# A change to a kernel

A Trainium2 kernel in raw Bass. Each change is traced through the code before it is run; then its result is given, and at the end why.

## The inputs

From the reference program:

~~~python
kernel_name = 'mk_flamingo_gated_d1_seqx_r4_dd8f09'
~~~

The reference program's inputs, by name, type and shape:

~~~text
x: float32 [8, 256, 256]
ctx_1024: float32 [8, 120, 256]
g_xattn: float32 [1]
g_ffn: float32 [1]
L0_xattn_Wq: float32 [256, 16, 16]
L0_xattn_Wk: float32 [256, 4, 16]
L0_xattn_Wv: float32 [256, 4, 16]
L0_xattn_Wo: float32 [16, 256]
L0_ffn_gate_w: float32 [8, 256]
L0_ffn_gate_up_proj: float32 [8, 2048, 256]
L0_ffn_down_proj: float32 [8, 256, 1024]
~~~

## The kernel

This version passes the check below. Parts that the changes do not touch are left out, as marked.

~~~python
from contextlib import ExitStack
import numpy as np
import concourse.bass as bass
from concourse import mybir
F32 = mybir.dt.float32
F32R = mybir.dt.float32r
BF16 = mybir.dt.bfloat16
I32 = mybir.dt.int32
U32 = mybir.dt.uint32
ALU = mybir.AluOpType
ACT = mybir.ActivationFunctionType
AX = mybir.AxisListType
P = 128
B, S, D = 8, 256, 256
A = 120
KVH, GROUPS, HD = 4, 4, 16
E, I = 8, 1024
T = B * S
NT = T // P
TB = S // P
KC = D // P
HR = 2 * HD
EPS = 1e-5
NBLK = (2 * T + E * (P - 1)) // P
NCOL = NBLK + 5
# ... lines 26 to 30 left out
DN = (I // P) * D
RING = 4
# ... lines 33 to 35 left out
assert DN == PIECE
CAP = T + P
SLOTS = E * CAP // P
META = E
XW = D + E + 2
RSTD, SHIFT = E, E + 1
# ... lines 42 to 48 stand in the diff
NS = len(SETS)
OT_AT = TB * OW
RANK_AT = KVH * A
# ... lines 52 to 58 stand in the diff
    at = 0
    for name, n in (("ident", P), ("kcos", A), ("ksin", A), ("rope", S), ("before", P), ("prio", E),
                    ("base", E), ("limits", E * NT), ("earlier", E * E), ("blocks", NCOL),
                    ("first", E), ("alone", E), ("second", E), ("place", P), ("begin", SLOTS + 1), ("token", NT),
                    ("filler", 1)):
        CONSTS[name] = (at, at + n)
        at += n
    return at
NCONST = _const_columns()
NKV = 2 * KC * P + KC * KVH * HD + KC * E + 2
NWQ = KC * GROUPS * P
def build_program(nc, x_d, xT_d, ctx_d, kvw_d, wq_d, wo_d, woT_d, gu_d, dn_d, const_d, out_d):
    rows_d = nc.dram_tensor("rows_scratch", (T + P, XW), F32, kind="Internal").ap()
    ctx = ExitStack()
    with ctx:
        def sb(name, shape, dt=F32):
            return ctx.enter_context(nc.sbuf_tensor(name, shape, dt))
        def sem(name):
            return ctx.enter_context(nc.semaphore(name))
# ... lines 78 to 87 left out
        area = sb("area", [P, KC * B * A])
        ctxT = area[:, :].rearrange("p (k n) -> p k n", k=KC)
        route = sb("route", [P, 4 * A])
# ... lines 91 to 114 left out
        pick = route[:, 0:2 * NT * E].rearrange("p (t k e) -> p t k e", k=2, e=E)
        prod, wpart = (route[:, a:a + 4 * TB * E].rearrange("p (t k e) -> p t k e", k=2, e=E)
                       for a in (2 * NT * E, 2 * NT * E + 4 * TB * E))
        gaps = sb("gaps", [P, NT, 2])
        odds = sb("odds", [P, NT, 2])
# ... lines 120 to 125 left out
        slot_i = sb("slot_i", [P, 2, NT, 2], I32)
        slot_f = sb("slot_f", [P, 2, NT, 2])
        slot, place = slot_f[:, 0, :, :], slot_f[:, 1, :, :]
        value = sb("value", [P, NT, 2])
        token_at = sb("token_at", [P, SLOTS], I32)
        index_in = sb("index_in", [P, RING], I32)
# ... lines 132 to 135 left out
        endblk = sb("endblk", [P, E])
# ... lines 137 to 141 left out
        last_block = sb("last_block", [P, 1], I32)
        count_area = area[:, 0:E * NT]
        by_block = area[:, E * NT:E * NT + NCOL * E].rearrange("p (s e) -> p s e", e=E)
        by_base = area[:, E * NT + NCOL * E:E * NT + 2 * NCOL * E].rearrange("p (s e) -> p s e", e=E)
        by_piece = area[:, E * NT + 2 * NCOL * E:E * NT + 4 * NCOL * E].rearrange("p (n s e) -> p n s e", n=2, e=E)
        wraw = sb("wraw", [P, GU + DN])
        gu = sb("gu", [P, 2, 2, GU], F32R)
        dn = sb("dn", [P, 2, 2, DN], F32R)
        early = gu[:, 1, :, :].rearrange("p q n -> p (q n)").bitcast(F32)
        kbd = early[:, 0:B * KVH * A].rearrange("p (b h a) -> p b h a", b=B, h=KVH)
        krot = early[:, B * KVH * A:B * (KVH + 1) * A].rearrange("p (b a) -> p b a", b=B)
# ... lines 153 to 164 stand in the diff
        at += 2 * XW
        meta = late[:, at:at + KEEP * META]
        at += KEEP * META
        xs = late[:, at:at + D]
        at += D
        y = late[:, at:at + RING * D].rearrange("p (r d) -> p r d", r=RING)
        at += RING * D
        silu = late[:, at:at + I].rearrange("p (q n) -> p q n", q=2)
        at += I
        h = late[:, at:at + I].rearrange("p (q n) -> p q n", q=2)
        assert at + I <= KC * T
        xT = sb("xT", [P, 2, 2, KC, P], F32R)
        hT = sb("hT", [P, 2, 2, JH * P], F32R)
        misc = ctx.enter_context(nc.psum_tensor("misc", [P, 512], F32))
        qbank = ctx.enter_context(nc.psum_tensor("qbank", [P, 512], F32))
        sc = ctx.enter_context(nc.psum_tensor("sc", [P, TB, 512], F32))
        pT = ctx.enter_context(nc.psum_tensor("pT", [P, TB, 512], F32))
        att = ctx.enter_context(nc.psum_tensor("att", [P, TB, 512], F32))
        bank = [misc[:, :], qbank[:, :]] + [sc[:, i, :] for i in range(TB)] + [pT[:, i, :] for i in range(TB)] + [att[:, i, :] for i in range(TB)]
# ... lines 184 to 187 left out
        inv_ps = att[:, 0, INV_AT:INV_AT + SLOTS + 1]
        rank_ps = sc[:, 0, RANK_AT:RANK_AT + 4 * E].rearrange("p (t e) -> p t e", e=E)
        def c(name, n=P):
            a, b = CONSTS[name]
            return const[0:n, a:b]
        ident = c("ident")
        const_in, masks_in, wkv_in, wq_in, wo_in, woT_in = (
            sem(n) for n in ("const_in", "masks_in", "wkv_in", "wq_in", "wo_in", "woT_in"))
        ctx_in = [sem(f"ctx_in{g}") for g in range(3)]
        xT_in = [sem(f"xT_in{g}") for g in range(4)]
        x_in = [sem(f"x_in{b}") for b in range(B)]
        dve_step, pool_step, fills = sem("dve_step"), sem("pool_step"), sem("fills")
        wq_summed, col_psum, wq_ready, gc_ready, wog_psum, wo_ready, tanh_ready = (
            sem(n) for n in ("wq_summed", "col_psum", "wq_ready", "gc_ready", "wog_psum", "wo_ready", "tanh_ready"))
        k_psum, krot_ready, kbd_ready, v_psum, v_ready = (sem(n) for n in ("k_psum", "krot_ready", "kbd_ready", "v_psum", "v_ready"))
        moments1, moments2, rs_ready, rstd2_ready = (
            sem(n) for n in ("moments1", "moments2", "rs_ready", "rstd2_ready"))
        q_psum, qrot_ready, s_psum, shift_ready, exp_done = (
            sem(n) for n in ("q_psum", "qrot_ready", "s_psum", "shift_ready", "exp_done"))
        pT_psum, pT_copied, o_psum, on_ready, oT_psum, oT_ready, att_psum, top_done, x2_ready = (
            sem(n) for n in ("pT_psum", "pT_copied", "o_psum", "on_ready", "oT_psum", "oT_ready", "att_psum",
                             "top_done", "x2_ready"))
# ... lines 210 to 217 stand in the diff
        loads_ended = sem("loads_ended")
        w_in = [sem(f"w_in{p}") for p in range(3)]
        w_hi, w_lo, w_lo_first = sem("w_hi"), sem("w_lo"), sem("w_lo_first")
        x_loaded = [sem(f"x_loaded{p}") for p in range(2)]
        weights_kept, index_kept, index_settled, y_added, y_free = (
            sem(n) for n in ("weights_kept", "index_kept", "index_settled", "y_added", "y_free"))
        den_made, weight_made = sem("den_made"), sem("weight_made")
        x_staged, xT_made, xT_hi, xT_split = (sem(n) for n in ("x_staged", "xT_made", "xT_hi", "xT_split"))
        gu_made, silu_made, h_made, hT_made, hT_hi, hT_split, y_made, y_out = (
            sem(n) for n in ("gu_made", "silu_made", "h_made", "hT_made", "hT_hi", "hT_split", "y_made", "y_out"))
# ... lines 228 to 231 left out
        def dn_part(where, part, col, n):
            flat = dn[:, :, :, :].rearrange("p s q n -> p (s q n)")
            return flat[:, bass.ds(where * (2 * DN) + (part * DN + col), n)]
        def piece_of(where, part, p):
            return gu_part(where, part, p * PIECE, PIECE) if p < 2 else dn_part(where, part, 0, DN)
        def chunk_of(part, p, n):
# ... lines 238 to 243 stand in the diff
        def load_xT(eng, g):
            eng.dma_start(xT_all[:, :, SPAN * g:SPAN * (g + 1)], xT_d[:, :, SPAN * g:SPAN * (g + 1)])\
               .then_inc(xT_in[g], 16)
        def load_x(eng, b):
            eng.dma_start(x[:, TB * b:TB * b + TB, :], x_v[:, TB * b:TB * b + TB, :]).then_inc(x_in[b], 16)
        @block.sync
        def _(sp):
# ... lines 251 to 274 left out
            sp.dma_start(out_d[T:T + P, :], x_d[T:T + P, 0:D]).then_inc(zero_out, 16)
            sp.dma_start(rows_d[T:T + P, :], x_d[T:T + P, :]).then_inc(rows_filler, 16)
            out_v = out_d[0:T, :].rearrange("(t p) d -> p t d", p=P)
            rows_v = rows_d[0:T, :].rearrange("(t p) d -> p t d", p=P)
            def store_rows(g):
                a, z = TB * SETS[g][0], TB * (SETS[g][-1] + 1)
                sp.wait_ge(row_ready, g + 1)
                sp.wait_ge(rstd2_ready, z)
                sp.dma_start(rows_v[:, a:z, :], x[:, a:z, :]).then_inc(rows_out, 16)
            for b in range(B):
# ... lines 285 to 287 left out
                sp.dma_start(out_v[:, TB * b:TB * b + TB, :], x[:, TB * b:TB * b + TB, 0:D]).then_inc(out_init, 16)
# ... lines 289 to 294 left out
            sp.wait_ge(out_init, 16 * B)
            sp.wait_ge(zero_out, 16)
# ... lines 297 to 299 left out
        def _(pool):
# ... lines 301 to 306 left out
            pool.sem_inc(y_free, RING)
            pool.wait_ge(fills, 6)
            def split_low(e, p):
                pool.wait_ge(w_hi, 3 * e + (p + 1))
                where = e & 1
                nc.gpsimd.tensor_tensor(piece_of(where, 1, p), wraw[:, p * PIECE:(p + 1) * PIECE],
                                        piece_of(where, 0, p), ALU.subtract).then_inc(w_lo, 1)
            def split_low_first(p):
                pool.wait_ge(w_hi, p + 1)
                for n in range(PIECE // CHUNK):
                    nc.gpsimd.tensor_tensor(chunk_of(1, p, n), wraw[:, p * PIECE + n * CHUNK:p * PIECE + (n + 1) * CHUNK],
                                            chunk_of(0, p, n), ALU.subtract).then_inc(w_lo_first, 1)
            n_step = [0]
            def power(var, b, n, out, sig):
                tmp = vareps[:, n_step[0] % 4, 0:TB * n]
                n_step[0] += 1
                nc.gpsimd.tensor_scalar(tmp, var[:, TB * b:TB * (b + n), 1], EPS, None, ALU.add).then_inc(pool_step, 1)
                pool.wait_ge(pool_step, n_step[0])
                nc.gpsimd.tensor_tensor(out, tmp, expo[:, 0:1].broadcast_to([P, TB * n]), ALU.pow).then_inc(sig, n)
# ... lines 326 to 328 left out
            def second_norm(g):
                a, n = SETS[g][0], len(SETS[g])
# ... lines 331 to 333 left out
                pool.wait_ge(rstd2_ready, 2 * a + n)
                tmp = mean_rstd[:, g % 2, 0:TB * n]
                n_step[0] += 1
                nc.gpsimd.tensor_tensor(tmp, mv2[:, TB * a:TB * (a + n), 0], rstd, ALU.mult).then_inc(pool_step, 1)
# ... lines 338 to 352 stand in the diff
            score_scale(2, 2)
            pool.wait_ge(masks_in, 16)
            split_low_first(0)
# ... lines 356 to 364 stand in the diff
                    split_low_first(t)
# ... lines 366 to 372 stand in the diff
                nc.gpsimd.tensor_copy(into[:, i:i + 1], token_at[:, bass.ds(column(s), 1)]).then_inc(index_kept, 1)
            def gather(s, q, index):
                if not isinstance(s, int) or s >= 2:
                    pool.wait_ge(x_staged, s - 1)
                    pool.wait_ge(weights_kept, s - 1)
                pool.sem_inc(index_settled, 1)
                nc.gpsimd.indirect_dma_start(out=xg[:, q, :], out_offset=None, in_=rows_d,
                                             in_offset=bass.IndirectOffsetOnAxis(ap=index, axis=0))                  .then_inc(x_loaded[q], 16)
            def scatter(n, r, index):
                pool.wait_ge(y_out, n + 1)
                pool.sem_inc(index_settled, 1)
                nc.gpsimd.indirect_dma_start(
                    out=out_d, out_offset=bass.IndirectOffsetOnAxis(ap=index, axis=0),
                    in_=y[:, r, :], in_offset=None, compute_op=ALU.add).then_inc(y_added, 16)
# ... lines 387 to 396 left out
            def step(s, r):
                middle_piece(s)
                pool.wait_ge(index_kept, s * 2 + 4)
                here, ahead = (r + 1) % RING, (r + 2) % RING
                scatter(s - 1, r, index_out[:, r:r + 1])
                gather(s + 4, here % 2, index_in[:, here:here + 1])
                keep_index(index_out, s, here)
                keep_index(index_in, s + 5, ahead)
                end_pieces(s)
                pool.wait_ge(y_added, 16 * s)
                pool.sem_inc(y_free, 1)
            pool.wait_ge(token_at_ready, 1)
            pool.wait_ge(rows_filler, 16)
# ... lines 410 to 420 stand in the diff
            keep_index(index_in, RING, 0)
            pool.wait_ge(index_kept, 5)
            gather(RING, 0, index_in[:, 0:1])
            keep_index(index_in, RING + 1, 1)
            pool.wait_ge(zero_out, 16)
            pool.wait_ge(out_init, 16 * B)
            SURE = (FULL - 1) // RING
            with pool.Fori(0, SURE) as i:
                for u in range(RING):
                    step(i * RING + (u + 1), u)
# ... lines 431 to 442 left out
            pool.wait_ge(index_kept, last * 2 + 7)
# ... lines 444 to 447 left out
        def _(act):
# ... lines 449 to 464 left out
            def exponentials(b, j):
# ... lines 466 to 469 left out
                for hh in range(KVH):
                    ins = nc.scalar.activation(probs[:, b % 2, j, hh, :], score_ps(j)[:, hh, :], ACT.Exp,
                                               bias=shift[:, j, hh:hh + 1], scale=rs[:, t:t + 1])
                ins.then_inc(exp_done, 1)
# ... lines 474 to 484 left out
            def place_keys(g):
# ... lines 486 to 488 left out
                for hh in range(KVH):
                    rows = slice(HR * hh, HR * (hh + 1))
                    ins = nc.scalar.activation(kbd[rows, b0:b1, hh, :], krot[rows, b0:b1, :], ACT.Copy)
                ins.then_inc(kbd_ready, 1)
# ... lines 493 to 497 left out
            def second_odds(g):
                act.wait_ge(gap_ready, g + 1)
                act.wait_ge(rstd2_ready, 2 * SETS[g][0] + len(SETS[g]))
                for t in range(TB * SETS[g][0], TB * (SETS[g][-1] + 1)):
                    ins = nc.scalar.activation(odds[:, t, :], gaps[:, t, :], ACT.Exp, scale=x[:, t, D + RSTD:D + RSTD + 1])
                ins.then_inc(odds_ready, 1)
# ... lines 504 to 531 left out
            def x_high(s, par):
                act.wait_ge(xT_made, s + 1)
                nc.scalar.activation(xT[:, par, 0, :, :].rearrange("p c t -> p (c t)"), bank[7][:, 0:D],
                                     ACT.Copy).then_inc(xT_hi, 1)
            def gate(s, hf):
# ... lines 537 to 539 left out
                nc.scalar.activation(silu[:, hf, :], bank[2 * hf][:, :], ACT.Silu).then_inc(silu_made, 1)
            def h_high(s, hf):
                act.wait_ge(hT_made, 2 * s + hf + 1)
                nc.scalar.activation(hT[:, hf, 0, :], bank[4 + hf][:, :], ACT.Copy).then_inc(hT_hi, 1)
# ... lines 544 to 569 left out
            act.wait_ge(tables_ready, 1)
# ... lines 571 to 589 left out
        def _(pe):
            wka_v, wkb_v, wv_v, gw_v = (w.rearrange("p (c n) -> p c n", c=KC) for w in (wka, wkb, wv, gw))
            def project_keys(g, to_a, to_b):
# ... lines 593 to 596 left out
                for to, w in ((to_a, wka_v), (to_b, wkb_v)):
                    for k in range(KC):
                        mm = nc.tensor.matmul(to[:, 0:z - a], w[:, k, :], ctxT[:, k, a:z],
                                              start=(k == 0), stop=(k == KC - 1))
                mm.then_inc(k_psum, 1)
            def project_values(b0, b1, to):
                for b in range(b0, b1):
                    for k in range(KC):
                        mm = nc.tensor.matmul(to[:, (b - b0) * 64:(b - b0 + 1) * 64], ctxT[:, k, b * A:(b + 1) * A],
                                              wv_v[:, k, :], start=(k == 0), stop=(k == KC - 1))
                mm.then_inc(v_psum, 1)
# ... lines 608 to 610 left out
            def stay_warm(n):
                for _ in range(n):
                    nc.tensor.matmul(sc[:, 1, :], ident, const[:, 0:512], start=True, stop=True)
            def project_q(g):
# ... lines 615 to 617 left out
                for k in range(KC):
                    mm = nc.tensor.matmul(qbank[:, :], wqc[:, k, :], xT_all[:, k, SPAN * g:SPAN * (g + 1)],
                                          start=(k == 0), stop=(k == KC - 1))
                mm.then_inc(q_psum, 1)
# ... lines 622 to 629 left out
            def transpose_probs(b, j):
# ... lines 631 to 633 left out
                for hh in range(KVH):
                    mm = nc.tensor.transpose(pT[0:A, j, P * hh:P * (hh + 1)], probs[:, b % 2, j, hh, :], ident)
                mm.then_inc(pT_psum, 1)
            def mix_values(b, j):
# ... lines 638 to 640 left out
                for hh in range(KVH):
                    mm = nc.tensor.matmul(o_ps[:, j, hh, :], probsT[:, hh, P * j:P * (j + 1)], v[:, b, hh, :],
                                          start=True, stop=True)
                if j == TB - 1:
                    mm.then_inc(o_psum, 1)
            def transpose_o(b):
# ... lines 647 to 650 left out
                for j in range(TB):
                    mm = nc.tensor.transpose(misc[0:KVH * HD, OT_AT + P * j:OT_AT + P * (j + 1)],
                                             on[:, j, :, :].rearrange("p h d -> p (h d)"), ident)
                mm.then_inc(oT_psum, 1)
            def attend(b, j):
# ... lines 656 to 661 left out
                mm = nc.tensor.matmul(att[:, j, 0:D + E], oT[:, P * j:P * (j + 1)], wo[:, :], start=True, stop=True)
                if j == TB - 1:
                    mm.then_inc(att_psum, 1)
            def ranks(g):
                a, z = TB * SETS[g][0], TB * (SETS[g][-1] + 1)
                n = z - a
                wide = n + (z == NT)
                if g >= 1:
                    pe.wait_ge(slot_ready, g)
                pe.wait_ge(exp_done, TB * min(SETS[g][-1] + 3, B) - 1)
                out = rank_ps[:, 0:wide, :].rearrange("p t e -> p (t e)")
                nc.tensor.matmul(out, ones_bf[:, :], base_bf[:, :, :].broadcast_to([P, wide, E]), start=True, stop=False)
                for t in range(a):
                    nc.tensor.matmul(out, ones_bf[:, :], chosen[:, t:t + 1, :].broadcast_to([P, wide, E]),
                                     start=False, stop=False)
                pe.wait_ge(chosen_ready, g + 1)
                for t in range(a, z):
                    later = a + wide - (t + 1)
                    if later:
                        nc.tensor.matmul(rank_ps[:, t + 1 - a:wide, :].rearrange("p t e -> p (t e)"), ones_bf[:, :],
                                         chosen[:, t:t + 1, :].broadcast_to([P, later, E]), start=False, stop=False)
                nc.tensor.matmul(out, before_bf[:, :], chosen[:, a:a + wide, :].rearrange("p t e -> p (t e)"),
# ... lines 684 to 692 stand in the diff
            warm_up(12)
            pe.wait_ge(wkv_in, 16)
            project_keys(0, att[:, 0, :], att[:, 1, :])
            for k in range(KC):
                nc.tensor.matmul(misc[:, P:P + E], ones[:, :], gw_v[:, k, :], start=(k == 0), stop=(k == KC - 1))
            pe.wait_ge(wq_summed, 1)
            for k in range(KC):
                mm = nc.tensor.matmul(misc[:, 0:P], ones[:, :], wq[:, k, :], start=(k == 0), stop=(k == KC - 1))
            mm.then_inc(col_psum, 1)
# ... lines 702 to 705 left out
            for k in range(KC):
                mm = nc.tensor.matmul(misc[0:KVH * HD, WOG_AT:WOG_AT + E], woT[:, k, :], gc[:, k, :],
                                      start=(k == 0), stop=(k == KC - 1))
            mm.then_inc(wog_psum, 1)
# ... lines 710 to 713 left out
            project_values(0, B, pT[0:A, 1, :])
            project_q(1)
            pe.wait_ge(const_in, 16)
            for t in range(B + 1):
                if t + 1 < B:
# ... lines 719 to 730 stand in the diff
                    transpose_probs(t, 1)
# ... lines 732 to 738 stand in the diff
                        invert(b, group[0], group[-1])
                for j in range(TB):
                    if t >= 1:
                        attend(t - 1, j)
                    if t < B:
                        mix_values(t, j)
# ... lines 745 to 753 stand in the diff
                    pe.wait_ge(xT_split, s)
                for k in range(KC):
                    mm = nc.tensor.transpose(bank[7][:, k * P:(k + 1) * P], xs[:, k * P:(k + 1) * P], ident)
                mm.then_inc(xT_made, 1)
            def expand(s, par, hf, e):
                if hf == 0:
                    pe.wait_ge(xT_hi, s + 1)
# ... lines 761 to 764 left out
                for k in range(KC):
                    for xp, wp in ((0, 0), (0, 1), (1, 0)):
                        if hf == 0 and k == 0 and xp == 1:
                            pe.wait_ge(xT_split, s + 1)
                        for n, col in ((0, hf * HALF), (1, I + hf * HALF)):
                            mm = nc.tensor.matmul(bank[2 * hf + n][:, :], xT[:, par, xp, k, :],
                                                  gu_part(where, wp, k * 2 * I + col, HALF),
                                                  start=(k == 0 and xp == 0 and wp == 0), stop=(k == KC - 1 and xp == 1))
                mm.then_inc(gu_made, 1)
            def transpose_h(s, hf):
# ... lines 775 to 777 left out
                for j in range(JH):
                    mm = nc.tensor.transpose(bank[4 + hf][:, j * P:(j + 1) * P], h[:, hf, j * P:(j + 1) * P], ident)
                mm.then_inc(hT_made, 1)
            def contract(s, hf, e):
# ... lines 782 to 785 left out
                for j in range(JH):
                    for hp, wp in ((0, 0), (0, 1), (1, 0)):
                        mm = nc.tensor.matmul(bank[6][:, 0:D], hT[:, hf, hp, j * P:(j + 1) * P],
# ... lines 789 to 791 left out
                if hf == 1:
                    mm.then_inc(y_made, 1)
            def expert_of(s):
                return pe.value_load(tab[0:1, 0, bass.ds(s, 1)], min_val=0, max_val=E - 1)
            def step(s, par, first=False):
                e = expert_of(s)
                expand(s, par, 0, e)
# ... lines 799 to 801 left out
                    contract(s - 1, 0, e_before)
                transpose_x(s + 1)
                expand(s, par, 1, e)
                transpose_h(s, 0)
# ... lines 806 to 814 stand in the diff
                step(i * 2 + 2, 0)
            def steps_while_used(i, u):
                s = i * 4 + (FULL - 1 + u)
                used = pe.value_load(tab[0:1, 3, bass.ds(s, 1)], min_val=0, max_val=1)
# ... lines 819 to 830 left out
        def _(dve):
            V = nc.vector
            n_step = [0]
            def link(ins):
                n_step[0] += 1
                ins.then_inc(dve_step, 1)
                dve.wait_ge(dve_step, n_step[0])
            def moments(b, of, into, sig):
# ... lines 839 to 841 left out
                for t in range(TB * b, TB * b + TB):
                    dve.wait_ge(dve_step, n_step[0] - TB + 1 + t - TB * b)
# ... lines 844 to 847 left out
            def rope_keys(g):
# ... lines 849 to 853 left out
                V.tensor_tensor(kr, by_batch(0), both("kcos"), ALU.mult).then_inc(dve_step, 1)
                V.tensor_tensor(tmp, by_batch(1), both("ksin"), ALU.mult).then_inc(dve_step, 1)
                n_step[0] += 2
                dve.wait_ge(dve_step, n_step[0])
                V.tensor_tensor(kr, kr, tmp, ALU.add).then_inc(krot_ready, 1)
# ... lines 859 to 865 left out
            def softmax_shift(b):
# ... lines 867 to 872 left out
                V.tensor_tensor(shift[:, :, :], negmax[:, :, :],
                                rs[:, TB * b:TB * (b + 1)].rearrange("p (j o) -> p j o", o=1).broadcast_to([P, TB, KVH]),
                                ALU.mult).then_inc(shift_ready, TB)
            def normalise_o(b):
# ... lines 877 to 880 left out
                V.tensor_tensor(on[:, :, :, :], o_ps[:, :, :, 0:HD],
                                rden[:, :, :].rearrange("p j (h o) -> p j h o", o=1).broadcast_to([P, TB, KVH, HD]),
                                ALU.mult).then_inc(on_ready, 1)
            def best_two(b):
                dve.wait_ge(att_psum, b + 1)
                for j in range(TB):
                    V.max(top[:, TB * b + j, :], att[:, j, D:D + E]).then_inc(dve_step, 1)
                    n_step[0] += 1
                dve.wait_ge(dve_step, n_step[0])
                V.tensor_tensor(ties[:, TB * b:TB * (b + 1), :, :],
# ... lines 891 to 898 stand in the diff
                n = z - a
                both = ties[:, a:z, :, :]
                link(V.tensor_tensor(both, both, c("prio").rearrange("p (o q e) -> p o q e", o=1, q=1)
                                     .broadcast_to([P, n, 2, E]), ALU.mult))
                def first_of(k):
                    link(V.tensor_reduce(best[:, 0:n, 0], ties[:, a:z, k, :], AX.X, ALU.max))
                    link(V.tensor_tensor(pick[:, a:z, k, :], ties[:, a:z, k, :], best[:, 0:n, :].broadcast_to([P, n, E]),
                                         ALU.is_equal))
                first_of(0)
                link(V.scalar_tensor_tensor(out=ties[:, a:z, 1, :], in0=pick[:, a:z, 0, :], scalar=-2.0 * E,
                                            in1=ties[:, a:z, 1, :], op0=ALU.mult, op1=ALU.add))
                first_of(1)
                V.tensor_tensor(chosen[:, a:z, :], pick[:, a:z, 0, :], pick[:, a:z, 1, :], ALU.add)\
                 .then_inc(chosen_ready, 1)
            def add_residual(b):
                rows = x[:, TB * b:TB * b + TB, 0:D]
                V.tensor_tensor(rows, att[:, :, 0:D], rows, ALU.add).then_inc(x2_ready, 1)
# ... lines 916 to 918 left out
            def logit_gap(g):
                a, z = tiles_of(g)
                V.tensor_tensor(gaps[:, a:z, :], top[:, a:z, 0:2], top[:, a:z, 0:1].broadcast_to([P, z - a, 2]),
                                ALU.subtract).then_inc(gap_ready, 1)
            def ranks_of_picks(g):
# ... lines 924 to 926 left out
                link(V.tensor_tensor(prod[:, 0:n, :, :], pick[:, a:z, :, :],
                                     rank_ps[:, 0:n, :].rearrange("p t (o e) -> p t o e", o=1).broadcast_to([P, n, 2, E]),
                                     ALU.mult))
            def slots(g):
                a, z = tiles_of(g)
                n = z - a
                whole = lambda ap, i: ap[:, i, a:z, :].rearrange("p t k -> p (t k)")
                with nc.allow_low_precision(reason="whole numbers below 2 ** 24"):
                    link(V.tensor_reduce(whole(slot_i, 0), prod[:, 0:n, :, :].rearrange("p t k e -> p (t k) e"),
# ... lines 936 to 956 stand in the diff
                    link(V.tensor_copy(from_begin, inv_ps))
                else:
                    link(V.tensor_tensor(from_begin, inv_ps, from_begin, ALU.add))
            def find_tokens():
# ... lines 961 to 975 stand in the diff
            V.tensor_tensor(wq, wq, raw_wq[:, :, 3, :], ALU.add).then_inc(wq_summed, 1)
            dve.wait_ge(wq_summed, 1)
            dve.wait_ge(col_psum, 1)
            for k in range(KC):
                ins = V.scalar_tensor_tensor(out=wqc[:, k, :], in0=misc[:, 0:P], scalar=-1.0 / D, in1=wq[:, k, :],
                                             op0=ALU.mult, op1=ALU.add)
                if k < KC - 1:
                    ins.then_inc(dve_step, 1)
                    n_step[0] += 1
                else:
                    dve.wait_ge(dve_step, n_step[0])
                    ins.then_inc(wq_ready, 1)
            for k in range(KC):
                ins = V.scalar_tensor_tensor(out=gc[:, k, :], in0=misc[:, P:P + E], scalar=-1.0 / D,
                                             in1=gw[:, k * E:(k + 1) * E], op0=ALU.mult, op1=ALU.add)
                if k < KC - 1:
                    ins.then_inc(dve_step, 1)
                    n_step[0] += 1
                else:
                    dve.wait_ge(dve_step, n_step[0])
                    ins.then_inc(gc_ready, 1)
# ... lines 997 to 1008 left out
            V.tensor_scalar(wo[0:KVH * HD, D:D + E], misc[0:KVH * HD, WOG_AT:WOG_AT + E], tg[0:KVH * HD, 0:1], None,
                            ALU.mult).then_inc(wo_ready, 1)
            rope_keys(1)
            first_moments(1)
            for t in range(B + 1):
                ranked = ENDS.get(t - 2)
# ... lines 1015 to 1022 left out
                if t == 0:
                    rope_keys(2)
                    first_moments(2)
                    first_moments(3)
                    dve.wait_ge(masks_in, 16)
                    link(V.tensor_copy(before_bf[:, :], c("before")))
                    link(V.tensor_copy(base_bf[:, 0, :], c("base")))
                    link(V.memset(chosen[:, NT:NT + 1, :], 0.0))
# ... lines 1031 to 1042 stand in the diff
                    add_residual(t - 1)
                if t < B:
                    normalise_o(t)
                if t == B:
                    second_moments(t - 1)
                if t - 1 in ENDS:
                    choose(ENDS[t - 1])
                    if t < B:
                        logit_gap(ENDS[t - 1])
                if 1 <= t < B:
                    second_moments(t - 1)
            ranks_of_picks(NS - 1)
# ... lines 1055 to 1067 stand in the diff
            link(V.tensor_reduce(startblk[:, :], cum, AX.X, ALU.add))
            all_blocks = c("blocks").rearrange("p (s o) -> p s o", o=1).broadcast_to([P, NCOL, E])
            for_blocks = lambda ap: ap.rearrange("p (o e) -> p o e", o=1).broadcast_to([P, NCOL, E])
# ... lines 1071 to 1076 stand in the diff
            link(V.tensor_tensor(tabf[:, 3, :], tabf[:, 3, :], c("blocks"), ALU.add))
            link(V.tensor_scalar(tabf[:, 0, :], c("blocks"), endblk[:, E - 1:E], None, ALU.is_lt))
            V.tensor_tensor(tab[:, 4, :], tabf[:, 3, :], tabf[:, 0, :], ALU.mult).then_inc(bases_ready, 1)
# ... lines 1080 to 1086 stand in the diff
                                        in1=startblk[:, :], op0=ALU.add, op1=ALU.add))
            link(V.scalar_tensor_tensor(out=piece_code[:, 0, :], in0=nblk[:, :], scalar=1.0, in1=c("alone"),
                                        op0=ALU.is_equal, op1=ALU.mult))
            link(V.tensor_tensor(piece_code[:, 0, :], piece_code[:, 0, :], c("first"), ALU.add))
            link(V.tensor_copy(piece_code[:, 1, :], c("second")))
            for n in range(2):
                link(V.tensor_tensor(by_piece[:, n, :, :], for_blocks(piece_at[:, n, :]), all_blocks, ALU.is_equal))
                link(V.tensor_tensor(by_piece[:, n, :, :], by_piece[:, n, :, :], for_blocks(piece_code[:, n, :]),
                                     ALU.mult))
            link(V.tensor_reduce(tabf[:, 1:3, :].rearrange("p n s -> p (n s)"),
# ... lines 1097 to 1106 stand in the diff
                    dve.wait_ge(hT_made, 2 * s + hf - 1)
                V.tensor_tensor(h[:, hf, :], silu[:, hf, :], bank[2 * hf + 1][:, :], ALU.mult).then_inc(h_made, 1)
            def h_low(s, hf):
                dve.wait_ge(hT_hi, 2 * s + hf + 1)
                V.tensor_tensor(hT[:, hf, 1, :], bank[4 + hf][:, :], hT[:, hf, 0, :], ALU.subtract)\
                 .then_inc(hT_split, 1)
            def weigh(s, last=False):
# ... lines 1114 to 1116 left out
                V.tensor_reduce(den[:, :], kept, AX.X, ALU.add).then_inc(den_made, 1)
# ... lines 1118 to 1121 left out
                V.tensor_scalar(scale, meta[:, bass.ds((s & (KEEP - 1)) * META + e, 1)], den[:, 0:1], tg[:, 1:2],
                                ALU.mult, ALU.mult).then_inc(weight_made, 1)
                dve.wait_ge(weight_made, s + 1)
                dve.wait_ge(y_made, s + 1)
                if last:
                    dve.wait_ge(y_free, s + RING)
                else:
                    dve.wait_ge(y_free, s + 1)
                out = y[:, 0, :] if last else y[:, :, :].rearrange("p r d -> p (r d)")[:, bass.ds((s & (RING - 1)) * D, D)]
                V.tensor_scalar(out, bank[6][:, 0:D], scale, None, ALU.mult).then_inc(y_out, 1)
            def step(s, par, first=False):
                product(s, 0)
                if not first:
                    h_low(s - 1, 1)
                x_low(s + 1, 1 - par)
                product(s, 1)
# ... lines 1138 to 1144 stand in the diff
                step(i * 2 + 2, 0)
            def steps_while_used(i, u):
                s = i * 4 + (FULL - 1 + u)
                used = dve.value_load(tab[0:1, 3, bass.ds(s, 1)], min_val=0, max_val=1)
# ... lines 1149 to 1231 left out
~~~

## The check

Each version is built for the chip and then run in the instruction-level simulator with its race detector on. The run must end, and the outputs must be finite and agree with the reference within bounds. A version can fail by a data race, a semaphore race, a deadlock, NaN or inf, wrong values, a read of memory that it has not written, or a refusal by the build. The simulator fills memory that was never written with NaN and refuses most reads of bytes that still belong to an earlier tile.

## Change 1, to the kernel above

~~~diff
--- before.py
+++ after.py
@@ -42,7 +42,7 @@
 KEEP = 16
 HO = HD + 1
 OW = KVH * HO
-SETS = ((0, 1), (2, 3), (4,), (5,), (6,), (7,))
+SETS = ((0, 1), (2, 3), (4, 5), (6,), (7,))
 KEYS = ((0, 1), (1, 4), (4, 8))
 SET_OF = {b: g for g, s in enumerate(SETS) for b in s}
 ENDS = {s[-1]: g for g, s in enumerate(SETS)}
@@ -52,7 +52,8 @@
 KO = KVH * HD + E
 INV_AT = D + E
 PICKS = 2 * TB
-DEPTH = 3
+DEPTH = 4
+BY_POOL = 2
 WOG_AT = 160
 CONSTS = {}
 def _const_columns():
@@ -153,12 +154,16 @@
         probs = early[:, B * (KVH + 1) * A:(B * (KVH + 1) + 2 * TB * KVH) * A]\
             .rearrange("p (q j h a) -> p q j h a", q=2, j=TB, h=KVH)
         hits = dn[:, 1, :, :].rearrange("p q n -> p (q n)").bitcast(F32)
-        at_place = hits[:, 0:DEPTH * PICKS * P].rearrange("p (q i n) -> p q i n", q=DEPTH, i=PICKS)
-        at = DEPTH * PICKS * P
-        upto = hits[:, at:at + DEPTH * PICKS * (SLOTS + 1)].rearrange("p (q i n) -> p q i n", q=DEPTH, i=PICKS)
-        at += DEPTH * PICKS * (SLOTS + 1)
-        from_begin = hits[:, at:at + SLOTS + 1]
-        assert at + SLOTS + 1 <= 2 * DN
+        at = DEPTH * PICKS * (SLOTS + 1)
+        upto = hits[:, 0:at].rearrange("p (q i n) -> p q i n", q=DEPTH, i=PICKS)
+        places = [hits[:, at + q * PICKS * P:at + (q + 1) * PICKS * P] for q in range(DEPTH - 1)]
+        assert at + (DEPTH - 1) * PICKS * P <= 2 * DN
+        at = E * NT + 2 * NCOL * E
+        places.append(area[:, at:at + PICKS * P])
+        at_place = [ap.rearrange("p (i n) -> p i n", i=PICKS) for ap in places]
+        at += 2 * NCOL * E
+        from_begin = area[:, at:at + SLOTS + 1]
+        assert at + SLOTS + 1 <= KC * B * A and PICKS * P <= 2 * NCOL * E
         late = xT_all[:, :, :].rearrange("p k n -> p (k n)")
         at = 0
         xg = late[:, at:at + 2 * XW].rearrange("p (q n) -> p q n", q=2)
@@ -210,8 +215,8 @@
         chosen_ready, rank_psum, slot_ready, value_ready, gap_ready, odds_ready, row_ready = (
             sem(n) for n in ("chosen_ready", "rank_psum", "slot_ready", "value_ready", "gap_ready", "odds_ready",
                              "row_ready"))
-        hits_ready, upto_ready, inverted, token_at_ready, rows_out, rows_filler, out_init, zero_out = (
-            sem(n) for n in ("hits_ready", "upto_ready", "inverted", "token_at_ready", "rows_out", "rows_filler",
+        hits_ready, last_hits, upto_ready, inverted, token_at_ready, rows_out, rows_filler, out_init, zero_out = (
+            sem(n) for n in ("hits_ready", "last_hits", "upto_ready", "inverted", "token_at_ready", "rows_out", "rows_filler",
                              "out_init", "zero_out"))
         bases_ready, experts_ready, tables_ready, all_landed = (
             sem(n) for n in ("bases_ready", "experts_ready", "tables_ready", "all_landed"))
@@ -238,6 +243,8 @@
             if p < 2:
                 return gu[:, 0, part, p * PIECE + n * CHUNK:p * PIECE + (n + 1) * CHUNK]
             return dn[:, 0, part, n * CHUNK:(n + 1) * CHUNK]
+        def tiles_of(g):
+            return TB * SETS[g][0], TB * (SETS[g][-1] + 1)
         x_v = x_d[0:T, :].rearrange("(t p) d -> p t d", p=P)
         SPAN = 2 * S
         EARLY_CONST = CONSTS["before"][0]
@@ -338,15 +345,31 @@
                 pool.wait_ge(pool_step, n_step[0])
                 nc.gpsimd.tensor_scalar(x[:, TB * a:TB * (a + n), D + SHIFT], tmp, -1.0, None, ALU.mult)\
                   .then_inc(rstd2_ready, n)
-            def mark_places(b):
-                g = SET_OF[b]
+            def share_out(g):
+                a, z = tiles_of(g)
+                n = z - a
+                pool.wait_ge(odds_ready, g + 1)
+                n_step[0] += 1
+                nc.gpsimd.tensor_tensor(wpart[:, 0:n, :, :], pick[:, a:z, :, :],
+                                        odds[:, a:z, :].rearrange("p t (k o) -> p t k o", o=1).broadcast_to([P, n, 2, E]),
+                                        ALU.mult).then_inc(pool_step, 1)
+                pool.wait_ge(pool_step, n_step[0])
+                nc.gpsimd.tensor_tensor(x[:, a:z, D:D + E], wpart[:, 0:n, 0, :], wpart[:, 0:n, 1, :], ALU.add)\
+                  .then_inc(row_ready, 1)
+            def place_values(g):
+                a, z = tiles_of(g)
                 pool.wait_ge(slot_ready, g + 1)
+                nc.gpsimd.tensor_tensor(
+                    value[:, a:z, :], c("token")[:, a:z].rearrange("p (t o) -> p t o", o=1).broadcast_to([P, z - a, 2]),
+                    place[:, a:z, :], ALU.subtract).then_inc(value_ready, 1)
+                pool.wait_ge(value_ready, g + 1)
+            def mark_places(b, n):
                 if b >= DEPTH:
                     pool.wait_ge(inverted, b - DEPTH + 1)
-                for i in range(PICKS):
+                for i in range(n):
                     t, k = TB * b + i // 2, i % 2
-                    ins = nc.gpsimd.tensor_scalar(at_place[:, b % DEPTH, i, :], c("place"), place[:, t, k:k + 1], None,
-                                                  ALU.is_equal)
+                    ins = nc.gpsimd.tensor_scalar(at_place[b % DEPTH][:, i, :], c("place"), place[:, t, k:k + 1],
+                                                  value[:, t, k:k + 1], ALU.is_equal, ALU.mult)
                 ins.then_inc(hits_ready, 1)
             score_scale(0, 1)
             score_scale(1, 1)
@@ -356,9 +379,11 @@
             for t in range(1, B + 1):
                 if t in (2, 4):
                     score_scale(t + 2, 2)
-                for b in range(B):
-                    if SETS[SET_OF[b]][-1] + 2 == t:
-                        mark_places(b)
+                if t - 2 in ENDS:
+                    share_out(ENDS[t - 2])
+                    place_values(ENDS[t - 2])
+                    for b in SETS[ENDS[t - 2]]:
+                        mark_places(b, PICKS)
                 if t - 1 in ENDS:
                     second_norm(ENDS[t - 1])
                 if t in (1, 2):
@@ -366,7 +391,9 @@
                 if t == 2:
                     pool.wait_ge(w_lo_first, 3 * (PIECE // CHUNK))
                     pool.sem_inc(w_lo, 3)
-            mark_places(B - 1)
+            share_out(NS - 1)
+            place_values(NS - 1)
+            mark_places(B - 1, BY_POOL)
             def column(s):
                 return pool.value_load(tab[0:1, 4, bass.ds(s, 1)], min_val=0, max_val=SLOTS - 1)
             def keep_index(into, s, i):
@@ -410,11 +437,14 @@
             pool.wait_ge(rows_out, 16 * NS)
             gather(0, 0, token_at[:, 0:1])
             pool.wait_ge(bases_ready, 1)
-            for s in range(1, RING):
+            keep_index(index_in, 1, 1)
+            pool.wait_ge(index_kept, 1)
+            gather(1, 1, index_in[:, 1:2])
+            for s in range(2, RING):
                 keep_index(index_in, s, s)
             keep_index(index_out, 0, 0)
-            pool.wait_ge(index_kept, 4)
-            for s in range(1, RING):
+            pool.wait_ge(index_kept, RING)
+            for s in range(2, RING):
                 gather(s, s % 2, index_in[:, s:s + 1])
             pool.wait_ge(tables_ready, 1)
             end_pieces(0)
@@ -684,9 +714,11 @@
                                  start=False, stop=True).then_inc(rank_psum, 1)
             def invert(b, first, last):
                 pe.wait_ge(hits_ready, b + 1)
+                if b == B - 1:
+                    pe.wait_ge(last_hits, 1)
                 pe.wait_ge(upto_ready, b + 1)
                 for i in range(PICKS):
-                    mm = nc.tensor.matmul(inv_ps, at_place[:, b % DEPTH, i, :], upto[:, b % DEPTH, i, :],
+                    mm = nc.tensor.matmul(inv_ps, at_place[b % DEPTH][:, i, :], upto[:, b % DEPTH, i, :],
                                           start=(b == first and i == 0), stop=(b == last and i == PICKS - 1))
                 mm.then_inc(inverted, 1)
             pe.wait_ge(fills, 4)
@@ -719,12 +751,14 @@
                     scores(t + 1, 0)
                 if t < B:
                     transpose_probs(t, 0)
-                if t - 2 in ENDS:
-                    ranks(ENDS[t - 2])
                 if t + 1 < B:
                     scores(t + 1, 1)
+                if t < B and t - 2 in ENDS:
+                    ranks(ENDS[t - 2])
                 if t >= 1:
                     transpose_o(t - 1)
+                if t == B:
+                    ranks(NS - 2)
                 if t < B:
                     if t == 0:
                         pe.wait_ge(v_ready, 1)
@@ -732,7 +766,7 @@
                 if t == 0:
                     project_keys(2, att[:, 0, :], att[:, 1, :])
                     pe.wait_ge(wo_ready, 2)
-                if t - 3 in ENDS:
+                if t < B and t - 3 in ENDS:
                     pe.wait_ge(x2_ready, t - 1)
                     group = SETS[ENDS[t - 3]]
                     for b in group:
@@ -745,9 +779,12 @@
                 if t in (1, 3):
                     project_q((t + 1) // 2 + 1)
             pe.wait_ge(x2_ready, B)
-            invert(B - 2, B - 2, B - 1)
+            late = SETS[NS - 3][0]
+            for b in SETS[NS - 3]:
+                invert(b, late, B - 1)
             ranks(NS - 1)
-            invert(B - 1, B - 2, B - 1)
+            invert(B - 2, late, B - 1)
+            invert(B - 1, late, B - 1)
             def transpose_x(s):
                 pe.wait_ge(x_staged, s + 1)
                 if not isinstance(s, int) or s >= 1:
@@ -806,9 +843,9 @@
                 if not first:
                     contract(s - 1, 1, e_before)
             pe.wait_ge(pT_copied, TB * B)
-            stay_warm(10)
+            stay_warm(4)
             transpose_x(0)
-            pe.wait_ge(tables_ready, 1)
+            pe.wait_ge(experts_ready, 1)
             step(0, 0, first=True)
             with pe.Fori(0, PAIRS) as i:
                 step(i * 2 + 1, 1)
@@ -891,8 +928,6 @@
                                 att[:, :, D:D + E].rearrange("p j (k e) -> p j k e", k=1).broadcast_to([P, TB, 2, E]),
                                 top[:, TB * b:TB * (b + 1), 0:2].rearrange("p j (k e) -> p j k e", e=1)
                                 .broadcast_to([P, TB, 2, E]), ALU.is_equal).then_inc(top_done, 1)
-            def tiles_of(g):
-                return TB * SETS[g][0], TB * (SETS[g][-1] + 1)
             def choose(g):
                 a, z = tiles_of(g)
                 dve.wait_ge(top_done, SETS[g][-1] + 1)
@@ -936,21 +971,22 @@
                                          AX.X, ALU.add))
                 link(V.tensor_scalar(whole(slot_i, 1), whole(slot_i, 0), P - 1, None, ALU.bitwise_and))
                 V.tensor_copy(slot_f[:, :, a:z, :], slot_i[:, :, a:z, :]).then_inc(slot_ready, 1)
-                V.scalar_tensor_tensor(
-                    out=value[:, a:z, :], in0=slot_i[:, 1, a:z, :], scalar=-1.0,
-                    in1=c("token")[:, a:z].rearrange("p (t o) -> p t o", o=1).broadcast_to([P, n, 2]),
-                    op0=ALU.mult, op1=ALU.add).then_inc(value_ready, 1)
             def mark_slots(b):
-                g = SET_OF[b]
-                dve.wait_ge(slot_ready, g + 1)
-                dve.wait_ge(value_ready, g + 1)
+                dve.wait_ge(slot_ready, SET_OF[b] + 1)
                 if b >= DEPTH:
                     dve.wait_ge(inverted, b - DEPTH + 1)
-                for i in range(PICKS):
+                V.tensor_tensor(upto[:, b % DEPTH, :, :],
+                                c("begin").rearrange("p (o n) -> p o n", o=1).broadcast_to([P, PICKS, SLOTS + 1]),
+                                slot[:, TB * b:TB * (b + 1), :].rearrange("p t (k o) -> p (t k) o", o=1)
+                                .broadcast_to([P, PICKS, SLOTS + 1]), ALU.is_le).then_inc(upto_ready, 1)
+            def mark_last_places():
+                b = B - 1
+                dve.wait_ge(value_ready, NS)
+                for i in range(BY_POOL, PICKS):
                     t, k = TB * b + i // 2, i % 2
-                    ins = V.tensor_scalar(upto[:, b % DEPTH, i, :], c("begin"), slot[:, t, k:k + 1], value[:, t, k:k + 1],
-                                          ALU.is_le, ALU.mult)
-                ins.then_inc(upto_ready, 1)
+                    ins = V.tensor_scalar(at_place[b % DEPTH][:, i, :], c("place"), place[:, t, k:k + 1],
+                                          value[:, t, k:k + 1], ALU.is_equal, ALU.mult)
+                ins.then_inc(last_hits, 1)
             def add_places(g):
                 dve.wait_ge(inverted, SETS[g][-1] + 1)
                 if g == 0:
@@ -961,15 +997,10 @@
                 add_places(NS - 1)
                 V.scalar_tensor_tensor(out=token_at[:, :], in0=from_begin[:, 0:SLOTS], scalar=c("filler"),
                                        in1=from_begin[:, 1:SLOTS + 1], op0=ALU.add, op1=ALU.subtract).then_inc(token_at_ready, 1)
-            def share_out(g):
-                a, z = tiles_of(g)
-                n = z - a
-                dve.wait_ge(odds_ready, g + 1)
-                link(V.tensor_tensor(wpart[:, 0:n, :, :], pick[:, a:z, :, :],
-                                     odds[:, a:z, :].rearrange("p t (k o) -> p t k o", o=1).broadcast_to([P, n, 2, E]),
-                                     ALU.mult))
-                V.tensor_tensor(x[:, a:z, D:D + E], wpart[:, 0:n, 0, :], wpart[:, 0:n, 1, :], ALU.add)\
-                 .then_inc(row_ready, 1)
+            def x_low(s, par):
+                dve.wait_ge(xT_hi, s + 1)
+                V.tensor_tensor(xT[:, par, 1, :, :].rearrange("p c t -> p (c t)"), bank[7][:, 0:D],
+                                xT[:, par, 0, :, :].rearrange("p c t -> p (c t)"), ALU.subtract).then_inc(xT_split, 1)
             dve.wait_ge(wq_in, 16)
             link(V.tensor_tensor(wq, wq, raw_wq[:, :, 1, :], ALU.add))
             link(V.tensor_tensor(wq, wq, raw_wq[:, :, 2, :], ALU.add))
@@ -1031,12 +1062,11 @@
                 elif t + 3 < B:
                     first_moments(t + 3)
                 if ranked is not None:
-                    share_out(ranked)
                     for b in SETS[ranked]:
                         mark_slots(b)
                 if t >= 1:
                     best_two(t - 1)
-                    if t - 3 in ENDS:
+                    if t < B and t - 3 in ENDS:
                         add_places(ENDS[t - 3])
                     if t == B:
                         logit_gap(NS - 1)
@@ -1055,13 +1085,12 @@
             slots(NS - 1)
             totals = rank_ps[:, TB, :]
             mark_slots(B - 1)
+            mark_last_places()
             link(V.tensor_copy(ends_f[:, :], totals))
             cmp_ = count_area.rearrange("p (e n) -> p e n", e=E)
             link(V.tensor_tensor(cmp_, ends_f[:, :].rearrange("p (e o) -> p e o", o=1).broadcast_to([P, E, NT]),
                                  c("limits").rearrange("p (e n) -> p e n", e=E), ALU.is_gt))
             link(V.tensor_reduce(nblk[:, :], cmp_, AX.X, ALU.add))
-            share_out(NS - 1)
-            find_tokens()
             cum = count_area[:, 0:E * E].rearrange("p (e n) -> p e n", e=E)
             link(V.tensor_tensor(cum, c("earlier").rearrange("p (e n) -> p e n", e=E),
                                  nblk[:, :].rearrange("p (o e) -> p o e", o=1).broadcast_to([P, E, E]), ALU.mult))
@@ -1071,6 +1100,7 @@
             link(V.tensor_tensor(endblk[:, :], startblk[:, :], nblk[:, :], ALU.add))
             link(V.tensor_scalar(skip[:, :], nblk[:, :], -1.0, float(CAP // P), ALU.mult, ALU.add))
             link(V.memset(skip[:, E - 1:E], 0.0))
+            find_tokens()
             link(V.tensor_tensor(by_block, for_blocks(endblk[:, :]), all_blocks, ALU.is_le))
             link(V.tensor_tensor(by_base, by_block, for_blocks(skip[:, :]), ALU.mult))
             link(V.tensor_reduce(tabf[:, 3, :], by_base, AX.X, ALU.add))
@@ -1080,7 +1110,8 @@
             link(V.tensor_copy(tab[:, 3, :], tabf[:, 0, :]))
             link(V.tensor_reduce(tabf[:, 0, :], by_block, AX.X, ALU.add))
             link(V.tensor_scalar(tab[:, 0, :], tabf[:, 0, :], float(E - 1), None, ALU.min))
-            link(V.tensor_scalar(last_block[:, :], endblk[:, E - 1:E], -1.0, None, ALU.add))
+            V.tensor_scalar(last_block[:, :], endblk[:, E - 1:E], -1.0, None, ALU.add).then_inc(experts_ready, 1)
+            x_low(0, 0)
             link(V.tensor_copy(piece_at[:, 0, :], startblk[:, :]))
             link(V.tensor_scalar(piece_at[:, 1, :], nblk[:, :], 1.0, -float(NCOL), ALU.is_equal, ALU.mult))
             link(V.scalar_tensor_tensor(out=piece_at[:, 1, :], in0=piece_at[:, 1, :], scalar=1.0,
@@ -1097,10 +1128,6 @@
                                  by_piece.rearrange("p n s e -> p (n s) e"), AX.X, ALU.add))
             link(V.tensor_copy(tab[:, 1, :], tabf[:, 2, :]))
             V.tensor_tensor(tab[:, 2, :], tabf[:, 1, :], tabf[:, 2, :], ALU.add).then_inc(tables_ready, 1)
-            def x_low(s, par):
-                dve.wait_ge(xT_hi, s + 1)
-                V.tensor_tensor(xT[:, par, 1, :, :].rearrange("p c t -> p (c t)"), bank[7][:, 0:D],
-                                xT[:, par, 0, :, :].rearrange("p c t -> p (c t)"), ALU.subtract).then_inc(xT_split, 1)
             def product(s, hf):
                 dve.wait_ge(silu_made, 2 * s + hf + 1)
                 if not isinstance(s, int) or s >= 1:
@@ -1138,7 +1165,6 @@
                 h_low(s, 0)
                 if not first:
                     weigh(s - 1)
-            x_low(0, 0)
             step(0, 0, first=True)
             with dve.Fori(0, PAIRS) as i:
                 step(i * 2 + 1, 1)
~~~

### Trace

1. Hunks in order.
 - SETS becomes five sets: (0,1) (2,3) (4,5) (6) (7). NS=5, ENDS={1:0, 3:1, 5:2, 6:3, 7:4}.
 - DEPTH=4, BY_POOL=2.
 - `hits` is re-laid. `at_place[3]` and `from_begin` move to `area`.
 - Semaphore `last_hits` is added, and `tiles_of` is hoisted.
 - Pool gains `share_out` (reads `pick`, `odds`; writes `wpart`, `x`) and `place_values`; `mark_places` multiplies by `value`.
 - Pool gathers block 1 earlier, with new `index_kept` counts.
 - PE: `invert` waits on `last_hits`, `ranks` moves, the last invert group is b=4..7, and step 0 waits on `experts_ready`.
 - DVE: `mark_slots` becomes one `tensor_tensor`, `mark_last_places` is new, `share_out` is removed, `find_tokens` and `x_low(0, 0)` move, `experts_ready` is incremented.

2. Space. DN=2048, SLOTS=8·2176/128=136, NCOL=39+5=44. `upto` takes 4·4·137=2192 words and three places take 1536, 3728 in all against 2·DN=4096. In `area`, `at_place[3]` is 832..1344, inside `by_piece` (832..1536), and `from_begin` is 1536..1673 of 1920. `wpart` and `prod` have 64 words each, and four tiles need 4·2·8=64. All fit.

3. Does `at_place[3]` collide with `ctxT` or `by_piece`? Its first write is b=3 at Pool t=5, after `slot_ready` ≥ 2, which follows PE's ranks(1), itself issued after `project_keys(2, ...)` at t=0. PE matmuls complete in program order per the Trainium skill's TensorE page, so the `ctxT` reads are over. `by_piece` is written after `find_tokens()`, where `dve.wait_ge(inverted, SETS[g][-1] + 1)` asks for 8. Both ends are held.

4. Ring reuse and deadlock. PE inverts b=0,1 at t=4 and b=2,3 at t=6, then 4,5, ranks(4), 6, 7 after the loop. Pool marks 4,5 at t=7 (needs `inverted` 1 and 2), 6 at t=8 (needs 3), 7 last (needs 4). DVE's `mark_slots` asks for the same counts. All are met by t=6, so no cycle forms. `hits_ready` rises once per b to 8; columns 2 and 3 of b=7 are covered by `pe.wait_ge(last_hits, 1)`. DVE's write of them follows its own `inverted` ≥ 4 wait in `mark_slots(B - 1)`.

5. Inversion arithmetic. Previously the lhsT was 0/1 and the rhs carried the value; now the reverse. The product per pick is unchanged. `value` is token minus `place`, as before. `start` falls at b=4, i=0 and `stop` at b=7. No other write to att bank 0 comes between, because `attend` has ended and `ranks` writes sc. `add_places` runs at t=4 (g 0), t=6 (g 1) and in `find_tokens`, so each group is added once. Between groups 0 and 1, `pe.wait_ge(x2_ready, t - 1)` at t=6 asks for 5, which DVE's t=5 gives after its t=4 read.

6. Operands. The Pool `tensor_scalar` takes two fp32 [P,1] scalars from SBUF, of one dtype as required. The `is_le` form has both inputs at [P,4,137], with (t k) contiguous. No Pool operand is in PSUM.

7. Is `pick` complete when Pool's `share_out(g)` reads it? It waits only on `pool.wait_ge(odds_ready, g + 1)`. ACT raises that after `act.wait_ge(gap_ready, g + 1)` and a `rstd2_ready` wait. For g=0..3 DVE runs `choose(ENDS[t - 1])` and then `if t < B: logit_gap(ENDS[t - 1])`, so `gap_ready` follows the linked writes of `pick`. Those four sets are ordered.

8. The last set differs. At t=8 DVE runs best_two(7), then `if t == B: logit_gap(NS - 1)`, then add_residual(7), second_moments(7), and only then choose(4), whose `first_of` writes `pick[:, 14:16, k, :]`. So `gap_ready` reaches 5 before choose(4) starts. The other input to `odds_ready`, `rstd2_ready` ≥ 2·7+1=15, comes from Pool's second_norm(4), which needs the second moments of b=7. These too are made before choose(4).

9. Could an earlier Pool wait cover it? Before `share_out(NS - 1)` Pool has met `slot_ready` ≥ 4 for place_values(3), `inverted` ≥ 3 for b=6, and second_norm(4)'s waits. slots(3) runs earlier in DVE's t=8 pass; `inverted` 3 is from PE's t=6. None follows choose(4). The wait that would follow it, `slot_ready` ≥ 5, is in `place_values(NS - 1)`, one call too late. No printed Pool line waits on `chosen_ready`. Lines 331 to 333 of `second_norm` are left out; they serve the statistics.

10. In the old order DVE itself ran `share_out(NS - 1)` after slots(4), so its own linked steps protected `pick`. The move to Pool drops that. Pool's `nc.gpsimd.tensor_tensor(wpart..., pick[:, a:z, :, :], ...)` and DVE's `is_equal` writes to the same bytes are unordered. Even if choose(4) usually ends first in time, no semaphore says so.

11. Remaining places. `index_kept`: 1 after the first keep, then 2 and 3 plus one output keep make 4=RING, as waited. `experts_ready` follows the linked write of `tab[:, 0, :]`, the row PE loads in step 0, and follows DVE's last reads of `inv_ps` and `totals`. The moved `x_low(0, 0)` waits on ACT's `xT_hi`. If ACT's first x_high stood behind `act.wait_ge(tables_ready, 1)` this would be a cycle; ACT's calls are left out, so that is undecided. gather(0) and transpose_x(0) do not need `tables_ready`.

12. Moved `ranks`: it still writes sc bank 0 columns 480..511, and the scores now ahead of it go to the other bank. ranks(3) at t=8 asks for `exp_done` 15, so scores of b=7, j=0 have been read. Nothing new there.

13. Weighing: the unordered read of `pick` for the last set is in the printed lines on every schedule. An ACT-side cycle is only possible through unseen lines. The forecast is a data race between Pool's share_out(4) and DVE's choose(4) over `pick[:, 14:16]`.

Verdict before the run: it fails with a data race (chance of passing: 9 in 100).

### Result

The version failed with a data race.

~~~text
RaceCondition: Single-core race (core 0)
READ(route) without proper synchronization with prior op WRITE(route) which is DVE instruction #219, but this READ is only synchronized with DVE instructions through #216.
Prior Instruction I-7559 : DVE TensorTensor wait:S[dve_step]>=118 out=[dt.float32@route_set+224:[[480, 128], [16, 2], [1, 8]]] in=[dt.float32@ties_set+224:[[256, 128], [16, 2], [1, 8]], dt.float32@best_set:[[4, 128], [1, 2], [0, 8]]] op=AluOpType.is_equal  update:S[dve_step]++1
Current Instruction I-297 :  PL TensorTensor wait:S[odds_ready]>=5 out=[dt.float32@route_set+320:[[480, 128], [1, 32]]] in=[dt.float32@route_set+224:[[480, 128], [1, 32]], dt.float32@odds_set+28:[[32, 128], [1, 4], [0, 8]]] op=AluOpType.mult  update:S[pool_step]++1
~~~

## Trying a fix

Steps 7 to 10 found this fault. Pool's I-297, `wait:S[odds_ready]>=5`, is `share_out(NS - 1)` reading `pick` at `route_set+224`; DVE's I-7559, write #219, is `first_of` in `choose(NS - 1)`, while the read is ordered only through #216. A wait on `chosen_ready` inside `share_out` supplies the edge.

~~~diff
--- before.py
+++ after.py
@@ -349,4 +349,5 @@
                 a, z = tiles_of(g)
                 n = z - a
+                pool.wait_ge(chosen_ready, g + 1)
                 pool.wait_ge(odds_ready, g + 1)
                 n_step[0] += 1
~~~

`chosen_ready` rises once per set, by an instruction that DVE issues after the linked writes of both `pick` planes, so a count of `g + 1` orders every set. `choose(NS - 1)` waits for nothing that `share_out(NS - 1)` makes, so no cycle comes from the new wait. The main risk is a second fault hidden so far: `x_low(0, 0)` now stands before `tables_ready`, and the ACT calls it depends on are left out. Chance of passing: 77 in 100.

The patched version passed the check.

The pass confirms that the `chosen_ready` wait orders the last set's read of `pick` and closes no cycle; the patched version was not run on a chip. The patch cures the fault. For sets 0 to 3 `gap_ready` already follows `choose`, so the wait adds no order there. Given up is only the freedom of `share_out(NS - 1)` to start before DVE's add into `chosen`. The change stays whole, though no run tested its hunks singly. The run also ends the forecast's doubt about `x_low(0, 0)`.

## Why change 1 failed

The rule comes from the message and the code: a Pool read of bytes that DVE writes needs, directly or through another engine, a wait for a count that is reached only after that write. In the first kernel, where the last of six sets has number 5, DVE ran `share_out` itself, after choose(5), whose `pick` writes it had waited for through `link`.

A chip would be open to harm too. The Trainium skill's architecture page says engines synchronize only through semaphores and calls unsynced access to the same memory a real hazard; a stale `pick` would give wrong gate weights for the last batch. No run shows how often that would happen.

The trace in hindsight. The forecast was right. Step 8 decided it; steps 9 and 10 closed off other cover and named the lost protection.

One number in step 10 is false: the first kernel has six sets, so its DVE ran `share_out(NS - 1)` after slots(5), not slots(4). The argument of the step does not depend on it.

Step 9 rested partly on unprinted lines: 331 to 333 of `second_norm`, and the place of slots(3) in the t = 8 pass. The message's sync point #216, below #219, settles that nothing there covered the write. Step 11 left open a cycle through ACT's first `x_high` and `tables_ready`; the patched version passes, so there is no such cycle, and the check finds no second fault. Step 12 leaned on the unprinted body of `scores`.

To carry over. When a reader moves from the engine that produced its input to another engine, check that, for the first and last trips too, at least one wait ahead of it can pass only after the producer's write, where a special case such as `if t == B` may raise the semaphore early.
